# A change to a kernel

A Trainium2 kernel in raw Bass. Each change is traced through the code before it is run; then its result is given, and at the end why.

## The inputs

The reference program's inputs, by name, type and shape:

~~~text
L0_attn_x: float32 [1, 4096, 256]
L0_attn_ln_w: float32 [256]
L0_attn_ln_b: float32 [256]
L0_attn_W_in: float32 [256, 768]
L0_attn_conv_w: float32 [384, 3]
L0_attn_A: float32 [16, 16]
L0_attn_Bm: float32 [16, 384]
L0_attn_Cm: float32 [384, 16]
L0_attn_W_out: float32 [384, 256]
L0_ffn_sim_matrix: float32 [256, 16]
L0_ffn_gates: float32 [16]
L0_ffn_q_proj: float32 [16, 256, 128]
L0_ffn_k_proj: float32 [16, 256, 128]
L0_ffn_v_proj: float32 [16, 256, 128]
L0_ffn_o_proj: float32 [16, 128, 256]
L0_c: float32 [1, 256]
L0_wmod: float32 [256, 1536]
~~~

## The kernel

This version passes the check below. Parts that the changes do not touch are left out, as marked.

~~~python
from contextlib import ExitStack
import concourse.bass as bass
from concourse import mybir
F32 = mybir.dt.float32
F32R = mybir.dt.float32r
ALU = mybir.AluOpType
ACT = mybir.ActivationFunctionType
AX_X = mybir.AxisListType.X
def adaln_block_kernel(nc, x, ln_w, ln_b, w_in, conv_w, a_mat, a_mat_t, bm_t, cm_t, w_out,
                       sim, gates, q_proj, k_proj, v_proj, o_proj, cond, wmod, out):
    P = 128
    N, C = x.shape
# ... lines 13 to 15 left out
    S = a_mat.shape[0]
    TAPS = conv_w.shape[1]
    E, _, H = q_proj.shape
    BT = 512
    TT = BT // P
    NB = N // BT
    NT = N // P
    KG = N // BT
# ... lines 24 to 27 left out
    GT = BT * S // P
# ... lines 29 to 31 left out
    qk_dram = nc.dram_tensor("qk_scratch", (P, 2, N), F32).ap()
# ... lines 33 to 37 left out
    def upto(i, p, per, k=0):
        return i * (2 * per) + (p * per + k)
    def wait(eng, sem, value):
        if not isinstance(value, int) or value > 0:
            eng.wait_ge(sem, value)
    class Link:
# ... lines 44 to 48 left out
        def done(self, ins):
            ins.then_inc(self.sem, 1)
            self.n += 1
        def wait(self):
            self.eng.wait_ge(self.sem, self.base + self.n)
# ... lines 54 to 61 left out
    def following(i, p):
        return (i, 1) if p == 0 else (i + 1, 0)
    nc.disable_value_cache = True
    with ExitStack() as whole:
# ... lines 66 to 69 left out
        def sem(name):
            return whole.enter_context(nc.semaphore(name))
        sb = alloc(whole)
        ident = sb("ident", [P, P])
        ones_f = sb("ones_f", [P, P])
        ones_r = sb("ones_r", [1, P], F32R)
        modv = sb("modv", [P, 6, C])
        w_all = sb("w_all", [P, NT, E])
        inv_sum = sb("inv_sum", [P, TT, 1])
        mx = sb("mx", [P, TT, KG])
        ps = whole.enter_context(nc.psum_tensor("ps", [P, 8, 512], F32))
# ... lines 81 to 95 left out
        k_t = carve([N])
        v_all = carve([NT, H])
# ... lines 98 to 126 left out
        k_hi = memory_r[:, 0:N]
        q_hi = memory_r[:, N:N + 2 * BT].rearrange("p (q n) -> p q n", q=2)
# ... lines 129 to 167 left out
        acc = w_stage[:, 0:2 * H3].rearrange("p (a n) -> p a n", a=2)
        qk_st = w_stage[:, 2 * H3:2 * H3 + 4 * P].rearrange("p (a b n) -> p a b n", a=2, b=2)
# ... lines 170 to 222 left out
        u_ready = sem("u_ready")
        r_ready = sem("r_ready")
        bu_mm = sem("bu_mm")
# ... lines 226 to 236 left out
        x2_out = sem("x2_out")
# ... lines 238 to 249 left out
        xlo_ready = sem("xlo_ready")
# ... lines 251 to 254 left out
        w_ready = sem("w_ready")
        moe_mm = sem("moe_mm")
        moe_acc = sem("moe_acc")
        qk_mm = sem("qk_mm")
        qk_ready = sem("qk_ready")
        qk_out = [sem("qk_out0"), sem("qk_out1")]
        v_out = [sem("v_out0"), sem("v_out1")]
        kv_in = [sem(f"kv_in{g}") for g in range(NB)]
        q_in = sem("q_in")
        q_hi_ready = sem("q_hi_ready")
        k_hi_ready = sem("k_hi_ready")
        max_mm = sem("max_mm")
        max_red = sem("max_red")
# ... lines 268 to 270 left out
        MOE_BANKS, QK_BANK = 4, 7
        X0, X1, X2 = 4, 5, 6
        DVE_A, DVE_B, POOL_A, POOL_B = 4, 23, 2, 2
# ... lines 274 to 284 left out
        def tiles(i, p, t=0, n=1):
            return bass.ds(i * (2 * TT) + p * TT + t, n)
# ... lines 287 to 290 left out
        with nc.Block() as block:
            @block.sync
            def _(sp):
# ... lines 294 to 309 left out
                for dst, src in params:
                    sp.dma_start(dst, src).then_inc(params_in, 16)
# ... lines 312 to 339 left out
                def x2_store(i, p):
                    sp.wait_ge(x2_ready, upto(i, p, 1, 1))
                    sp.dma_start(tok_view(x2_dram)[:, tiles(i, p, 0, TT), :], x2).then_inc(x2_out, 16)
                def x_load(i, p):
                    sp.wait_ge(r_ready, upto(i, p, 1, 0))
                    sp.dma_start(xt, xv[:, tiles(i, p, 0, TT), :]).then_inc(x_in, 16)
# ... lines 346 to 355 left out
                def slot(i, p, ahead):
                    if ahead >= 2:
                        x_load(i + 1, p)
                    if ahead >= 1:
                        states_round(*following(i, p))
                        x2_store(*following(i, p))
# ... lines 362 to 368 stand in the diff
                                sp.wait_ge(xlo_ready, NB)
                                sp.wait_ge(w_ready, NB)
                                sp.wait_ge(moe_mm, (NB - 1) * STEPS)
                                sp.wait_ge(u_ready, NB)
                                sp.wait_ge(bu_mm, NB)
                            for n in range(2):
                                sp.wait_ge(qk_out[n], 16 * (g + 1) * TT // 2)
                                sp.wait_ge(v_out[n], 16 * (g + 1) * TT // 2)
                            sp.dma_start(k_t[:, g * BT:(g + 1) * BT], qk_dram[:, 1, g * BT:(g + 1) * BT]
                                         ).then_inc(kv_in[g], 16)
                            sp.dma_start(v_all[:, g * TT:(g + 1) * TT, :],
                                         v_dram.rearrange("(n p) h -> p n h", p=P)[:, g * TT:(g + 1) * TT, :]
                                         ).then_inc(kv_in[g], 16)
                            if g == 0:
                                sp.dma_start(q_st[:, 0], qk_dram[:, 0, 0:BT]).then_inc(q_in, 16)
                            if g == NB // 2:
                                sp.wait_ge(q_hi_ready, 1)
                                sp.dma_start(q_st[:, 1], qk_dram[:, 0, BT:2 * BT]).then_inc(q_in, 16)
                slots(sp, slot)
            @block.gpsimd
            def _(pool):
# ... lines 390 to 394 left out
                nc.gpsimd.memset(ones_f[:], 1.0).then_inc(pool_const, 1)
# ... lines 396 to 423 left out
                def residual(i, p):
                    pool.wait_ge(n2_ready, upto(i, p, 1, 1))
                    ga = modv[:, 2:3, :].to_broadcast([P, TT, C])
                    nc.gpsimd.tensor_tensor(hb, hb, ga, ALU.mult).then_inc(h_scaled, 1)
                    wait(pool, x2_out, upto(i, p, 16, 0))
                    wait(pool, h2_ready, upto(i, p, 1, 0))
                    pool.wait_ge(h_scaled, upto(i, p, 1, 1))
                    nc.gpsimd.tensor_tensor(x2, xt, hb, ALU.add).then_inc(r_ready, 1)
                def conv_out(i, p):
                    pool.wait_ge(csig_ready, upto(i, p, 1, 1))
                    nc.gpsimd.tensor_tensor(sg, sg, cv, ALU.mult).then_inc(u_ready, 1)
                def row_norms(i, p):
                    pool.wait_ge(sumsq_ready, upto(i, p, 1, 1))
                    wait(pool, w_ready, upto(i, p, 1, 0))
# ... lines 438 to 443 left out
                    nc.gpsimd.tensor_tensor(xt_lo[p], h2t, xt_hi[p].bitcast(F32), ALU.subtract
                                            ).then_inc(xlo_ready, 1)
# ... lines 446 to 464 left out
            def _(act):
# ... lines 466 to 471 left out
                nc.scalar.copy(win_hi, win).then_inc(win_hi_ready, 1)
                nc.scalar.copy(cm_parts[:], cm_ld).then_inc(cm_hi_ready, 1)
                act.wait_ge(mod_mm, 1)
                nc.scalar.copy(modv[:, 3], ps[:, X1, C:2 * C])
                nc.scalar.copy(modv[:, 2], ps[:, X1, 0:C]).then_inc(mod_copied, 1)
                def split_w(e0, e1):
                    for e in range(e0, e1):
                        act.wait_ge(w_in_sem[e % W_BUFS], 16 * 3 * (e // W_BUFS + 1))
                        nc.scalar.copy(w_hi[:, :, e], w_staged[e % W_BUFS]).then_inc(w_hi_ready, 1)
# ... lines 481 to 489 left out
                def project_out(i, p, first=False):
                    wait(act, conv_ready, upto(i, p, 1, 0))
                    wait(act, u_ready, upto(i, p, 1, 0))
# ... lines 493 to 496 left out
                    else:
                        nc.scalar.copy(data[:, :, 0:TAPS - 1], data[:, :, BT:BT + TAPS - 1]).then_inc(halo_ready, 1)
                        act.wait_ge(halo_ready, upto(i, p, 1, 0))
                    for f in range(2 * FI):
                        act.wait_ge(proj_mm, upto(i, p, 2 * FI, f + 1))
                        src = ps[:, X0 + (f + 2) % 3, :]
                        if f < FI:
                            nc.scalar.copy(data[:, f, TAPS - 1:], src)
                            nc.scalar.mul(cv[:, f], src, cw[:, f, TAPS - 1:TAPS]).then_inc(proj_evac, 1)
                        else:
                            if f == FI:
                                wait(act, out_mm, upto(i, p, 1, 0))
                            nc.scalar.activation(gy[:, f - FI], src, ACT.Sigmoid).then_inc(proj_evac, 1)
                def conv_sigmoid(i, p):
                    act.wait_ge(conv_ready, upto(i, p, 1, 1))
                    wait(act, bu_mm, upto(i, p, 1, 0))
                    act.wait_ge(ht_lo_ready, upto(i, p, 1, 1))
                    nc.scalar.activation(sg, cv, ACT.Sigmoid).then_inc(csig_ready, 1)
                def bu_store(i, p):
                    act.wait_ge(bu_mm, upto(i, p, 1, 1))
                    wait(act, bu_out, upto(i, p, 16, 0))
                    nc.scalar.copy(bu[:], ps[0:S, X1, :]).then_inc(bu_ready, 1)
# ... lines 519 to 529 left out
                def x_parts(i, p):
                    act.wait_ge(h2_transposed, upto(i, p, 1, 1))
                    act.wait_ge(sumsq_ready, upto(i, p, 1, 1))
                    src = ps[:, X1:X1 + 2, :]
# ... lines 534 to 537 left out
                    nc.scalar.copy(xt_hi[p], src).then_inc(h2t_ready, 1)
                def exp(i, p):
                    act.wait_ge(shifted_ready, upto(i, p, 1, 1))
                    nc.scalar.activation(shifted[:], shifted[:], ACT.Exp).then_inc(exp_ready, 1)
                def evacuate(i, p, t):
                    act.wait_ge(qk_mm, upto(i, p, TT, t + 1))
                    wait(act, qk_out[t % 2], upto(i, p, 16 * TT // 2, 16 * (t // 2)))
                    nc.scalar.copy(qk_st[:, t % 2], ps[:, QK_BANK, 0:2 * P].rearrange("p (a n) -> p a n", a=2)
                                   ).then_inc(qk_ready, 1)
                    act.wait_ge(qk_ready, upto(i, p, TT, t + 1))
# ... lines 548 to 553 stand in the diff
                conv_sigmoid(0, 0)
                split_w(3, 6)
                bu_store(0, 0)
                split_w(6, 9)
                def pieces(ahead, c, a, tile):
                    if ahead >= 2:
                        hidden(*a)
                    tile(0)
                    if ahead >= 2:
# ... lines 563 to 578 left out
                def slot(i, p, ahead):
                    if ahead:
                        pieces(ahead, following(i, p), (i + 1, p), lambda t: evacuate(i, p, t))
                    else:
                        act.wait_ge(q_in, 16)
                        act.wait_ge(moe_mm, (NB - 1) * STEPS)
                        nc.scalar.copy(q_hi[:, 0], q_st[:, 0]).then_inc(q_hi_ready, 1)
                        for t in range(TT):
                            for g in (2 * t, 2 * t + 1):
                                if g < NB - 1:
# ... lines 589 to 598 stand in the diff
                link, more = Link(dve, dve_a, DVE_A), Link(dve, dve_b, DVE_B)
                taps = Link(dve, conv_link, TAPS - 2)
                tt, tr, ts = nc.vector.tensor_tensor, nc.vector.tensor_reduce, nc.vector.tensor_scalar
                def split_w(e0, e1):
                    for e in range(e0, e1):
                        dve.wait_ge(w_hi_ready, e + 1)
                        tt(w_lo[:, :, e], w_staged[e % W_BUFS], w_hi[:, :, e].bitcast(F32), ALU.subtract
                           ).then_inc(w_lo_ready, 1)
                def stats(src, n, chain):
# ... lines 608 to 610 left out
                    chain.wait()
# ... lines 612 to 629 left out
                def norm_piece(n, i, p):
# ... lines 631 to 645 left out
                    else:
                        wait(dve, bu_mm, upto(i, p, 1, 0))
# ... lines 648 to 681 left out
                def gate_times_y(i, p):
                    dve.wait_ge(y_mm, upto(i, p, 1, 1))
                    dve.wait_ge(proj_evac, upto(i, p, 2 * FI, 2 * FI))
                    tt(gy, gy, ps[:, X0:X0 + FI, :], ALU.mult).then_inc(gy_ready, 1)
# ... lines 686 to 688 left out
                def x2_piece(n, i, p):
                    if n == 0:
# ... lines 691 to 693 left out
                        tt(x2, x2, out_ps, ALU.add).then_inc(x2_ready, 1)
# ... lines 695 to 699 left out
                    elif n == 2:
                        more.wait()
# ... lines 702 to 710 left out
                    else:
                        more.wait()
# ... lines 713 to 716 left out
                def route_piece(n, i, p):
# ... lines 718 to 778 left out
                    else:
                        link.wait()
                        nc.vector.tensor_copy(w_all[:, tiles(i, p, 0, TT), :], w_cur[:, p]).then_inc(w_ready, 1)
# ... lines 782 to 795 left out
                def max_piece(n):
                    g, t = divmod(n, TT)
                    dve.wait_ge(max_mm, n + 1)
                    tr(mx[:, t, g:g + 1], ps[:, X0 + n % 2, :], AX_X, ALU.max).then_inc(max_red, 1)
                def pow_copy(k):
                    dve.wait_ge(pow_mm, k)
                    nc.vector.tensor_copy(powers[:, k, pad:], ps[:, QK_BANK, 0:P])
                    nc.vector.tensor_copy(powers_t[:, k % 2], ps[:, QK_BANK, P:2 * P]).then_inc(pow_ready, 1)
# ... lines 804 to 826 left out
                ts(col_inv[:], ps[:, QK_BANK, 0:E], 1e-24, None, ALU.max).then_inc(col_ss, 1)
# ... lines 828 to 832 left out
                tt(win_lo, win, win_hi.bitcast(F32), ALU.subtract).then_inc(win_free, 1)
# ... lines 834 to 837 left out
                tt(xt_lo[1], ht, xt_hi[1].bitcast(F32), ALU.subtract).then_inc(ht_lo_ready, 1)
# ... lines 839 to 859 left out
                tt(sg, sg, cv, ALU.mult).then_inc(u_ready, 1)
# ... lines 861 to 865 left out
                tt(wout[:], wout[:], modv[:, 2:3, :].to_broadcast([P, FI, C]), ALU.mult).then_inc(wout_ready, 1)
# ... lines 867 to 888 left out
                def slot(i, p, ahead):
                    c, a = following(i, p), (i + 1, p)
                    dve.wait_ge(w_ready, upto(i, p, 1, 1))
                    for s in range(STEPS):
                        t, e = divmod(s, E)
                        dve.wait_ge(moe_mm, upto(i, p, STEPS, s + 1))
# ... lines 895 to 901 stand in the diff
                            nc.vector.scalar_tensor_tensor(out=dst, in0=src, scalar=w, in1=dst,
                                                           op0=ALU.mult, op1=ALU.add).then_inc(moe_acc, 1)
                        if ahead:
                            if s in DVE_PIECES:
                                kind, n = DVE_PIECES[s]
                                piece(n, kind, c, a, ahead)
# ... lines 908 to 917 left out
            def _(pe):
# ... lines 919 to 930 left out
                def next_power(k):
# ... lines 932 to 934 left out
                    nc.tensor.matmul(ps[:, QK_BANK, P:2 * P], m, mt, start=True, stop=True).then_inc(pow_mm, 1)
# ... lines 936 to 942 left out
                def project(f, i, p):
                    if f == 0:
                        pe.wait_ge(ht_lo_ready, upto(i, p, 1, 1))
                        wait(pe, x2_ready, upto(i, p, 1, 0))
                    wait(pe, proj_evac, upto(i, p, 2 * FI, f - 2))
                    cols = slice(f * P, (f + 1) * P)
                    for k in range(KC):
                        for n, (a, b) in enumerate(((win_hi, xt_hi), (win_hi, xt_lo), (win_lo, xt_hi))):
                            ins = nc.tensor.matmul(ps[:, X0 + (f + 2) % 3, :], a[:, k, cols], b[1 - p][:, k, :],
                                                   start=(k == 0 and n == 0), stop=(k == KC - 1 and n == 2))
                    ins.then_inc(proj_mm, 1)
                def input_term(i, p):
                    pe.wait_ge(u_ready, upto(i, p, 1, 1))
# ... lines 956 to 960 left out
                    ins.then_inc(bu_mm, 1)
                def carry_piece(i, p):
                    pe.wait_ge(w_ready, upto(i, p, 1, 0))
# ... lines 964 to 966 left out
                def scan_piece(k, i, p, first=False):
# ... lines 968 to 974 left out
                    src, dst = scan_s[k % 2], ps[:, X0, (k % 2) * GT:(k % 2 + 1) * GT]
# ... lines 976 to 1019 left out
                def max_piece(n):
                    g, t = divmod(n, TT)
                    if n == 0:
                        pe.wait_ge(q_hi_ready, 1)
                    pe.wait_ge(k_hi_ready, g + 1)
                    if n >= 2:
                        pe.wait_ge(max_red, n - 1)
                    nc.tensor.matmul(ps[:, X0 + n % 2, :], q_hi[:, 0, t * P:(t + 1) * P], k_hi[:, g * BT:(g + 1) * BT],
                                     start=True, stop=True).then_inc(max_mm, 1)
# ... lines 1029 to 1057 left out
                def slot(i, p, ahead):
                    c, a = following(i, p), (i + 1, p)
                    pe.wait_ge(xlo_ready, upto(i, p, 1, 1))
# ... lines 1061 to 1106 left out
        PB = 3
        pf = sb("pf", [P, PB, BT])
        p_hi = sb("p_hi", [P, PB, BT], F32R)
        p_lo = sb("p_lo", [P, PB, BT], F32R)
        p_sum = carve([2, BT], at=2 * N + 2 * BT)
        ot_hi = sb("ot_hi", [P, 2, BT], F32R)
        ot_lo = sb("ot_lo", [P, 2, BT], F32R)
        neg_max = sb("neg_max", [P, TT])
        neg_row = sb("neg_row", [1, 2, BT], F32R)
        w_out_s = sb("w_out_s", [P, 2, TT, E])
        y = carve([2, C], at=2 * N + 4 * BT)
        yo = carve([2, C], at=2 * N + 4 * BT + 2 * C)
        x2b = sb("x2b", [P, TT, C])
# ... lines 1120 to 1130 left out
        pf_ready = sem("pf_ready")
        p_hi_ready = sem("p_hi_ready")
        p_lo_ready = sem("p_lo_ready")
        p_summed = sem("p_summed")
        pv_mm = sem("pv_mm")
        sum_mm = sem("sum_mm")
        inv_sum_ready = sem("inv_sum_ready")
        w_out_ready = sem("w_out_ready")
        ot_hi_ready = sem("ot_hi_ready")
        ot_lo_ready = sem("ot_lo_ready")
        o_mm = sem("o_mm")
        y_acc = sem("y_acc")
# ... lines 1143 to 1154 stand in the diff
            start()
            body(0, 0, True, False)
            body(0, 1, False, False)
            with eng.Fori(1, NB // 2 - 1) as i:
                body(i, 0, False, False)
                body(i, 1, False, False)
            body(NB // 2 - 1, 0, False, False)
            body(NB // 2 - 1, 1, False, True)
            finish()
        with nc.Block() as block:
            @block.sync
            def _(sp):
# ... lines 1167 to 1169 left out
                def outputs(i, p):
                    wait(sp, yo_ready, upto(i, p, TT, 0))
                    sp.dma_start(x2b[:], tok_view(x2_dram)[:, tiles(i, p, 0, TT), :]).then_inc(x2_in, 16)
                    for t in range(TT):
                        sp.wait_ge(yo_ready, upto(i, p, TT, t + 1))
                        sp.dma_start(ov[:, tiles(i, p, t), :], yo[:, t % 2:t % 2 + 1, :]).then_inc(out_done[t % 2], 16)
# ... lines 1176 to 1180 left out
                for n in range(2):
                    sp.wait_ge(out_done[n], 16 * NB * TT // 2)
            @block.gpsimd
            def _(pool):
                def finish_tile(i, p, t):
                    pool.wait_ge(y_acc, upto(i, p, TT * E, (t + 1) * E))
                    wait(pool, out_done[t % 2], upto(i, p, 16 * TT // 2, 16 * (t // 2)))
                    nc.gpsimd.tensor_tensor(yo[:, t % 2], y[:, t % 2], modv[:, 5], ALU.mult).then_inc(yo_scaled, 1)
                    if t == 0:
                        pool.wait_ge(x2_in, upto(i, p, 16, 16))
                    pool.wait_ge(yo_scaled, upto(i, p, TT, t + 1))
                    nc.gpsimd.tensor_tensor(yo[:, t % 2], yo[:, t % 2], x2b[:, t], ALU.add).then_inc(yo_ready, 1)
                def body(i, p, first, last):
                    for j in range(NT):
                        pool.wait_ge(pf_ready, upto(i, p, NT, j + 1))
                        if j == 0:
                            wait(pool, sum_mm, upto(i, p, 1, -1))
                            apart(pool)
                            nc.gpsimd.tensor_copy(p_sum[:, p], pf[:, 0]).then_inc(p_summed, 1)
                        else:
                            pool.wait_ge(p_summed, upto(i, p, NT, j))
                            nc.gpsimd.tensor_tensor(p_sum[:, p], p_sum[:, p], pf[:, j % PB], ALU.add
                                                    ).then_inc(p_summed, 1)
                        if not first and j % PAIRS == LAG + 1 and j >= PAIRS:
                            finish_tile(*before(i, p), j // PAIRS - 1)
# ... lines 1206 to 1213 stand in the diff
                def load_q(i, p):
                    act.wait_ge(q_lo_ready, upto(i, p, 1, -1))
                    act.dma_start(q_st[:, p], qk_dram[:, 0, bass.ds(i * (2 * BT) + p * BT, BT)]).then_inc(q_in, 16)
                def split_q(i, p):
# ... lines 1218 to 1236 stand in the diff
                        if more and j == PB:
                            load_q(i + 1, p)
                        if first and j % 2 == 1 and j // 2 < NB - 2:
                            split_v(j // 2 + 2)
                        if first and j == O_FROM:
                            act.wait_ge(o_in, 16)
# ... lines 1243 to 1265 stand in the diff
                    dve.wait_ge(q_hi_ready, upto(i, p, 1, 1))
                    nc.vector.tensor_tensor(q_lo[:, p], q_st[:, p], q_hi[:, p].bitcast(F32), ALU.subtract
                                            ).then_inc(q_lo_ready, 1)
                def low_k(g):
                    dve.wait_ge(k_hi_ready, g + 1)
                    keys = slice(g * BT, (g + 1) * BT)
                    nc.vector.tensor_tensor(k_lo[:, keys], k_t[:, keys], k_hi[:, keys].bitcast(F32), ALU.subtract
                                            ).then_inc(k_lo_ready, 1)
                def low_v(g):
                    dve.wait_ge(v_hi_ready, g + 1)
                    keys = slice(g * TT, (g + 1) * TT)
                    nc.vector.tensor_tensor(v_lo[:, keys], v_all[:, keys], v_hi[:, keys].bitcast(F32), ALU.subtract
                                            ).then_inc(v_lo_ready, 1)
                def low_o(n):
                    dve.wait_ge(o_hi_ready, n + 1)
                    pair = slice(2 * n, 2 * n + 2)
                    nc.vector.tensor_tensor(o_lo[:, pair], o_stage[:, pair], o_hi[:, pair].bitcast(F32), ALU.subtract
                                            ).then_inc(o_lo_ready, 1)
# ... lines 1284 to 1290 stand in the diff
                    wait(dve, neg_mm, upto(i, p, 1, 0))
                    nc.vector.tensor_reduce(neg_max[:], mx[:], AX_X, ALU.max, negate=True).then_inc(neg_max_ready, 1)
                def start():
                    split_q(0, 0)
                    low_k(0)
                    for t in range(TT):
                        dve.wait_ge(max_mm, NT - TT + t + 1)
# ... lines 1298 to 1308 stand in the diff
                    t, pair = divmod(j, PAIRS)
                    dve.wait_ge(o_mm, upto(i, p, NT, j + 1))
                    for n in range(2):
                        e = 2 * pair + n
                        src, w = ps[:, Y_BANK + j % 2, n * C:(n + 1) * C], w_out_s[:, p, t, e:e + 1]
                        if e == 0:
                            wait(dve, yo_ready, upto(i, p, TT, t - 1))
                            nc.vector.tensor_scalar(y[:, t % 2], src, w, None, ALU.mult).then_inc(y_acc, 1)
                        else:
# ... lines 1318 to 1323 stand in the diff
                            (low_v if j % 2 else low_k)(j // 2 + 1)
                        if first and O_FROM < j <= O_FROM + E // 2:
                            low_o(j - O_FROM - 1)
# ... lines 1327 to 1351 stand in the diff
                def max_piece(i, p, j):
# ... lines 1353 to 1361 stand in the diff
                    wait(pe, neg_row_ready, upto(i, p, 1, 0))
                    for t in range(TT):
                        ins = nc.tensor.transpose(ps[0:1, NEG_BANK, t * P:(t + 1) * P], neg_max[:, t:t + 1], ident[:])
                    ins.then_inc(neg_mm, 1)
                def scores(i, p, j):
                    if j == 0:
                        pe.wait_ge(q_lo_ready, upto(i, p, 1, 1))
                        pe.wait_ge(neg_row_ready, upto(i, p, 1, 1))
                    wait(pe, p_hi_ready, upto(i, p, NT, j - 1))
                    keys, dst = slice(j * P, (j + 1) * P), ps[:, S_BANK + j % 2, :]
                    nc.tensor.matmul(dst, k_hi[:, keys], q_hi[:, p], start=True, stop=False)
                    nc.tensor.matmul(dst, k_hi[:, keys], q_lo[:, p], start=False, stop=False)
                    nc.tensor.matmul(dst, k_lo[:, keys], q_hi[:, p], start=False, stop=False)
                    nc.tensor.matmul(dst, ones_r[:], neg_row[:, p], start=False, stop=True).then_inc(s_mm, 1)
                def values(i, p, j):
                    if j == 0:
                        wait(pe, ot_lo_ready, upto(i, p, 1, -1))
                    pe.wait_ge(p_lo_ready, upto(i, p, NT, j + 1))
                    dst, buf = ps[:, O_BANK + p, :], j % PB
# ... lines 1381 to 1392 stand in the diff
                                               b[:, 2 * pair:2 * pair + 2].rearrange("p e c -> p (e c)"),
                                               start=(n == 0), stop=(n == 2))
                    ins.then_inc(o_mm, 1)
                def start():
                    pe.wait_ge(k_hi_ready, NB)
                    for t in range(TT):
                        nc.tensor.matmul(ps[:, MAX_BANK + t, :], q_hi[:, 0, t * P:(t + 1) * P], k_hi[:, N - BT:],
                                         start=True, stop=True).then_inc(max_mm, 1)
                    max_transposes(0, 0)
                def body(i, p, first, last):
                    for j in range(NT + LAG):
                        if first and j % TT == 0 and j < NT:
                            pe.wait_ge(k_lo_ready, j // TT + 1)
                        if first and j % TT == LAG:
                            pe.wait_ge(v_lo_ready, j // TT + 1)
# ... lines 1408 to 1431 stand in the diff
    import concourse.bacc as bacc
    from concourse.bass_utils import run_bass_kernel_spmd
    a = {name[3:]: np.asarray(value) for name, value in inputs.items()}
    n, c = a["attn_x"].shape[1:]
    by_column = lambda v: v.reshape(-1, 128).T
    laid = {
# ... lines 1438 to 1453 left out
~~~

## The check

Each version is built for the chip and then run in the instruction-level simulator with its race detector on. The run must end, and the outputs must be finite and agree with the reference within bounds. A version can fail by a data race, a semaphore race, a deadlock, NaN or inf, wrong values, a read of memory that it has not written, or a refusal by the build. The simulator fills memory that was never written with NaN and refuses most reads of bytes that still belong to an earlier tile.

## Change 1, to the kernel above

~~~diff
--- before.py
+++ after.py
@@ -362,7 +362,7 @@
                     if ahead >= 2:
                         scan_load(i + 1, p)
                     if ahead == 0:
-                        for g in range(NB):
+                        for g in range(NB - 1):
                             if g == 0:
                                 sp.wait_ge(h2t_ready, NB)
                                 sp.wait_ge(x2_out, 16 * NB)
@@ -548,6 +548,18 @@
                     cols = bass.ds(i * (2 * BT) + p * BT + t * P, P)
                     act.dma_start(qk_dram[:, :, cols], qk_st[:, t % 2]).then_inc(qk_out[t % 2], 16)
                     act.dma_start(v_dram[cols, :], acc[:, t % 2, 2 * H:]).then_inc(v_out[t % 2], 16)
+                def last_tile(t):
+                    tile, cols = NT - TT + t, slice(N - BT + t * P, N - BT + (t + 1) * P)
+                    act.wait_ge(qk_mm, tile + 1)
+                    act.wait_ge(qk_out[t % 2], 16 * (tile // 2))
+                    nc.scalar.copy(v_all[:, tile], acc[:, t % 2, 2 * H:])
+                    nc.scalar.copy(k_t[:, cols], ps[:, QK_BANK, P:2 * P])
+                    ins = nc.scalar.copy(k_hi[:, cols], ps[:, QK_BANK, P:2 * P])
+                    if t == TT - 1:
+                        ins.then_inc(k_hi_ready, 1)
+                    nc.scalar.copy(qk_st[:, t % 2, 0], ps[:, QK_BANK, 0:P]).then_inc(qk_ready, 1)
+                    act.wait_ge(qk_ready, tile + 1)
+                    act.dma_start(qk_dram[:, 0, cols], qk_st[:, t % 2, 0]).then_inc(qk_out[t % 2], 16)
                 split_w(0, 3)
                 hidden(0, 0)
                 project_out(0, 0, first=True)
@@ -589,10 +601,13 @@
                                     act.wait_ge(kv_in[g], 32)
                                     nc.scalar.copy(k_hi[:, g * BT:(g + 1) * BT], k_t[:, g * BT:(g + 1) * BT]
                                                    ).then_inc(k_hi_ready, 1)
-                            evacuate(i, p, t)
-                        for n in range(2):
-                            act.wait_ge(qk_out[n], 16 * NB * TT // 2)
-                            act.wait_ge(v_out[n], 16 * NB * TT // 2)
+                            if t == 0:
+                                act.wait_ge(x2_out, 16 * NB)
+                                act.wait_ge(xlo_ready, NB)
+                                act.wait_ge(w_ready, NB)
+                                act.wait_ge(u_ready, NB)
+                                act.wait_ge(bu_mm, NB)
+                            last_tile(t)
                 slots(act, slot)
             @block.vector
             def _(dve):
@@ -895,7 +910,10 @@
                         src, w, dst = ps[:, s % MOE_BANKS, 0:H3], w_cur[:, p, t, e:e + 1], acc[:, t % 2]
                         if e == 0:
                             wait(dve, qk_mm, upto(i, p, TT, t - 1))
-                            wait(dve, v_out[t % 2], upto(i, p, 16 * TT // 2, 16 * (t // 2)))
+                            if ahead or t < 2:
+                                wait(dve, v_out[t % 2], upto(i, p, 16 * TT // 2, 16 * (t // 2)))
+                            else:
+                                dve.wait_ge(qk_ready, NT - TT + t - 1)
                             ts(dst, src, w, None, ALU.mult).then_inc(moe_acc, 1)
                         else:
                             dve.wait_ge(moe_acc, upto(i, p, STEPS, s))
@@ -1143,12 +1161,34 @@
         yo_ready = sem("yo_ready")
         yo_scaled = sem("yo_scaled")
         x2_in = sem("x2_in")
+        tail_scaled = sem("tail_scaled")
+        tail_summed = sem("tail_summed")
+        tail_acc = sem("tail_acc")
+        tail_joined = sem("tail_joined")
         out_done = [sem("out_done0"), sem("out_done1")]
         S_BANK, MAX_BANK, O_BANK, Y_BANK, NEG_BANK = 0, 2, 3, 5, 7
+        MAX_BANKS = (MAX_BANK, NEG_BANK)
+        SUM_BANK = Y_BANK
+        MAX_AT, n = {}, 0
+        for j in range(NT):
+            MAX_AT[j] = [n + m for m in range(2 if j % 5 == 4 else 1) if n + m < NT]
+            n += len(MAX_AT[j])
+        MAX_DONE = max(j for j in range(NT) if MAX_AT[j]) + 1
         O_FROM = 2 * NB
         LAG = 2
         PAIRS = E // 2
         assert TT * PAIRS == NT and TT * KG == NT
+        ACT_PAIRS = (1, 3, 5)
+        act_part = p_sum[:, 0].rearrange("p (a c) -> p a c", a=2)
+        def by_act(j):
+            return j % PAIRS in ACT_PAIRS
+        def n_act(j):
+            return sum(by_act(m) for m in range(j))
+        def n_dve(j):
+            return j - n_act(j)
+        ADDS = 2 * len(ACT_PAIRS) - 1
+        def last_user(j):
+            return j - PB + 1 if j >= PB else max(m for m in range(NT) if m % PB == j) + 1 - NT
         def before(i, p):
             return (i - 1, 1) if p == 0 else (i, 0)
         def cycle(eng, start, body, finish):
@@ -1206,8 +1246,23 @@
                     if not first:
                         finish_tile(*before(i, p), TT - 1)
                 def finish():
-                    for t in range(TT):
-                        finish_tile(NB // 2 - 1, 1, t)
+                    done = 0
+                    for j in range(NT):
+                        if not by_act(j):
+                            continue
+                        t, a = j // PAIRS, n_act(j)
+                        halves = [pf[:, a % PB, n * C:(n + 1) * C] for n in range(2)]
+                        total = act_part[:, t % 2]
+                        pool.wait_ge(tail_scaled, a + 1)
+                        if j % PAIRS == ACT_PAIRS[0]:
+                            wait(pool, tail_joined, t - 1)
+                            nc.gpsimd.tensor_tensor(total, halves[0], halves[1], ALU.add).then_inc(tail_summed, 1)
+                            done += 1
+                        else:
+                            for n in range(2):
+                                pool.wait_ge(tail_summed, done)
+                                nc.gpsimd.tensor_tensor(total, total, halves[n], ALU.add).then_inc(tail_summed, 1)
+                                done += 1
                 cycle(pool, lambda: None, body, finish)
             @block.scalar
             def _(act):
@@ -1218,19 +1273,20 @@
                     act.wait_ge(q_in, upto(i, p, 16, 16))
                     nc.scalar.copy(q_hi[:, p], q_st[:, p]).then_inc(q_hi_ready, 1)
                 def split_v(g):
-                    act.wait_ge(kv_in[g], 32)
+                    if g < NB - 1:
+                        act.wait_ge(kv_in[g], 32)
                     nc.scalar.copy(v_hi[:, g * TT:(g + 1) * TT], v_all[:, g * TT:(g + 1) * TT]).then_inc(v_hi_ready, 1)
                 def max_row(i, p):
                     act.wait_ge(neg_mm, upto(i, p, 1, 1))
                     nc.scalar.copy(neg_row[:, p], ps[0:1, NEG_BANK, :]).then_inc(neg_row_ready, 1)
                 def start():
-                    last_keys = slice(N - BT, N)
-                    act.wait_ge(kv_in[NB - 1], 32)
-                    nc.scalar.copy(k_hi[:, last_keys], k_t[:, last_keys]).then_inc(k_hi_ready, 1)
                     split_q(0, 1)
                     split_v(0)
                     split_v(1)
                     max_row(0, 0)
+                    for n in range(2):
+                        act.wait_ge(qk_out[n], 16 * NB * TT // 2)
+                        act.wait_ge(v_out[n], 16 * (NB - 1) * TT // 2)
                 def body(i, p, first, last):
                     more = not last and not (isinstance(i, int) and i == NB // 2 - 1)
                     for j in range(NT):
@@ -1243,23 +1299,40 @@
                         if first and O_FROM <= j < O_FROM + E // 2:
                             pair = slice(2 * (j - O_FROM), 2 * (j - O_FROM) + 2)
                             nc.scalar.copy(o_hi[:, pair], o_stage[:, pair]).then_inc(o_hi_ready, 1)
+                        if not last and j == MAX_DONE + 2:
+                            max_row(*following(i, p))
                         act.wait_ge(s_mm, upto(i, p, NT, j + 1))
-                        wait(act, p_summed, upto(i, p, NT, j - PB + 1))
-                        wait(act, p_lo_ready, upto(i, p, NT, j - PB + 1))
-                        wait(act, pv_mm, upto(i, p, NT, j - PB + 1))
+                        wait(act, p_summed, upto(i, p, NT, last_user(j)))
+                        wait(act, p_lo_ready, upto(i, p, NT, last_user(j)))
+                        wait(act, pv_mm, upto(i, p, NT, last_user(j)))
                         buf = j % PB
                         nc.scalar.activation(pf[:, buf], ps[:, S_BANK + j % 2, :], ACT.Exp, scale=SCALE
                                              ).then_inc(pf_ready, 1)
                         nc.scalar.activation(p_hi[:, buf], ps[:, S_BANK + j % 2, :], ACT.Exp, scale=SCALE
                                              ).then_inc(p_hi_ready, 1)
-                    if not last:
-                        max_row(*following(i, p))
+                    if more:
+                        split_q(i + 1, p)
                     act.wait_ge(pv_mm, upto(i, p, NT, NT))
                     wait(act, o_mm, upto(i, p, NT, -NT))
                     nc.scalar.copy(ot_hi[:, p], ps[:, O_BANK + p, :]).then_inc(ot_hi_ready, 1)
-                    if more:
-                        split_q(i + 1, p)
-                cycle(act, start, body, lambda: None)
+                def finish():
+                    act.wait_ge(w_out_ready, NB)
+                    act.wait_ge(p_summed, NB * NT)
+                    act.wait_ge(p_lo_ready, NB * NT)
+                    for j in range(NT):
+                        if not by_act(j):
+                            continue
+                        t, a = j // PAIRS, n_act(j)
+                        act.wait_ge(o_mm, (NB - 1) * NT + j + 1)
+                        if a >= PB:
+                            before_it = a - PB + 1
+                            act.wait_ge(tail_summed, 2 * before_it - (before_it + len(ACT_PAIRS) - 1) // len(ACT_PAIRS))
+                        for n in range(2):
+                            e = 2 * (j % PAIRS) + n
+                            ins = nc.scalar.mul(pf[:, a % PB, n * C:(n + 1) * C],
+                                                ps[:, Y_BANK + j % 2, n * C:(n + 1) * C], w_out_s[:, 1, t, e:e + 1])
+                        ins.then_inc(tail_scaled, 1)
+                cycle(act, start, body, finish)
             @block.vector
             def _(dve):
                 def split_q(i, p):
@@ -1284,7 +1357,7 @@
                 def max_piece(i, p, j):
                     dve.wait_ge(max_mm, upto(i, p, NT, j + 1))
                     t, g = divmod(j, KG)
-                    nc.vector.tensor_reduce(mx[:, t, g:g + 1], ps[:, MAX_BANK, :], AX_X, ALU.max
+                    nc.vector.tensor_reduce(mx[:, t, g:g + 1], ps[:, MAX_BANKS[j % 2], :], AX_X, ALU.max
                                             ).then_inc(max_red, 1)
                 def max_all(i, p):
                     dve.wait_ge(max_red, upto(i, p, NT, NT))
@@ -1298,11 +1371,10 @@
                         nc.vector.tensor_reduce(mx[:, t, KG - 1:KG], ps[:, MAX_BANK + t, :], AX_X, ALU.max
                                                 ).then_inc(max_red, 1)
                     max_all(0, 0)
-                    split_q(0, 1)
                     low_v(0)
                 def low_part(i, p, j):
                     dve.wait_ge(p_hi_ready, upto(i, p, NT, j + 1))
-                    wait(dve, pv_mm, upto(i, p, NT, j - PB + 1))
+                    wait(dve, pv_mm, upto(i, p, NT, last_user(j)))
                     nc.vector.tensor_tensor(p_lo[:, j % PB], pf[:, j % PB], p_hi[:, j % PB].bitcast(F32),
                                             ALU.subtract).then_inc(p_lo_ready, 1)
                 def accumulate(i, p, j):
@@ -1318,6 +1390,17 @@
                             dve.wait_ge(y_acc, upto(i, p, TT * E, t * E + e))
                             nc.vector.scalar_tensor_tensor(out=y[:, t % 2], in0=src, scalar=w, in1=y[:, t % 2],
                                                            op0=ALU.mult, op1=ALU.add).then_inc(y_acc, 1)
+                def low_output(i, p):
+                    dve.wait_ge(ot_hi_ready, upto(i, p, 1, 1))
+                    nc.vector.tensor_tensor(ot_lo[:, p], ps[:, O_BANK + p, :], ot_hi[:, p].bitcast(F32),
+                                            ALU.subtract).then_inc(ot_lo_ready, 1)
+                def softmax_sums(i, p):
+                    dve.wait_ge(sum_mm, upto(i, p, 1, 1))
+                    nc.vector.reciprocal(inv_sum[:, :, 0], ps[:, SUM_BANK, 0:TT]).then_inc(inv_sum_ready, 1)
+                    dve.wait_ge(inv_sum_ready, upto(i, p, 1, 1))
+                    nc.vector.tensor_tensor(w_out_s[:, p], w_all[:, tiles(i, p, 0, TT), :],
+                                            inv_sum[:].to_broadcast([P, TT, E]), ALU.mult).then_inc(w_out_ready, 1)
+                    dve.wait_ge(w_out_ready, upto(i, p, 1, 1))
                 def body(i, p, first, last):
                     for j in range(NT + LAG):
                         if first and j // 2 < NB - 1:
@@ -1327,25 +1410,58 @@
                         if 1 <= j <= NT:
                             low_part(i, p, j - 1)
                         if not last and j < NT:
-                            max_piece(*following(i, p), j)
-                        if not first and j >= LAG:
-                            accumulate(*before(i, p), j - LAG)
-                    if not last:
-                        max_all(*following(i, p))
-                    dve.wait_ge(sum_mm, upto(i, p, 1, 1))
-                    nc.vector.reciprocal(inv_sum[:, :, 0], ps[:, MAX_BANK, 0:TT]).then_inc(inv_sum_ready, 1)
-                    dve.wait_ge(inv_sum_ready, upto(i, p, 1, 1))
-                    nc.vector.tensor_tensor(w_out_s[:, p], w_all[:, tiles(i, p, 0, TT), :],
-                                            inv_sum[:].to_broadcast([P, TT, E]), ALU.mult).then_inc(w_out_ready, 1)
-                    dve.wait_ge(ot_hi_ready, upto(i, p, 1, 1))
-                    nc.vector.tensor_tensor(ot_lo[:, p], ps[:, O_BANK + p, :], ot_hi[:, p].bitcast(F32),
-                                            ALU.subtract).then_inc(ot_lo_ready, 1)
-                    dve.wait_ge(w_out_ready, upto(i, p, 1, 1))
-                    if not last and not (isinstance(i, int) and i == NB // 2 - 1):
-                        split_q(i + 1, p)
+                            for n in MAX_AT[j]:
+                                max_piece(*following(i, p), n)
+                            if j == MAX_DONE:
+                                max_all(*following(i, p))
+                            if j == MAX_DONE + 1:
+                                split_q(*following(i, p))
+                        if not first:
+                            if j == 0:
+                                low_output(*before(i, p))
+                            if j == 1:
+                                softmax_sums(*before(i, p))
+                            if j >= LAG:
+                                accumulate(*before(i, p), j - LAG)
                 def finish():
+                    i, p = NB // 2 - 1, 1
+                    low_output(i, p)
+                    softmax_sums(i, p)
+                    chain = 0
+                    def join(t, chain):
+                        dve.wait_ge(tail_summed, (t + 1) * ADDS)
+                        dve.wait_ge(tail_acc, chain)
+                        nc.vector.tensor_tensor(y[:, t % 2], y[:, t % 2], act_part[:, t % 2], ALU.add
+                                                ).then_inc(tail_joined, 1)
+                        dve.wait_ge(tail_joined, t + 1)
+                        dve.wait_ge(out_done[t % 2], 16 * ((NT - TT + t) // 2))
+                        nc.vector.tensor_tensor(yo[:, t % 2], y[:, t % 2], modv[:, 5], ALU.mult).then_inc(yo_scaled, 1)
+                        if t == 0:
+                            dve.wait_ge(x2_in, 16 * NB)
+                        dve.wait_ge(yo_scaled, NT - TT + t + 1)
+                        nc.vector.tensor_tensor(yo[:, t % 2], yo[:, t % 2], x2b[:, t], ALU.add).then_inc(yo_ready, 1)
                     for j in range(NT):
-                        accumulate(NB // 2 - 1, 1, j)
+                        if by_act(j):
+                            continue
+                        t, pair = divmod(j, PAIRS)
+                        dve.wait_ge(o_mm, (NB - 1) * NT + j + 1)
+                        for n in range(2):
+                            e = 2 * pair + n
+                            src, w = ps[:, Y_BANK + j % 2, n * C:(n + 1) * C], w_out_s[:, 1, t, e:e + 1]
+                            if e == 0:
+                                if t < 2:
+                                    dve.wait_ge(yo_ready, NT - TT)
+                                else:
+                                    dve.wait_ge(yo_scaled, NT - TT + t - 1)
+                                nc.vector.tensor_scalar(y[:, t % 2], src, w, None, ALU.mult).then_inc(tail_acc, 1)
+                            else:
+                                dve.wait_ge(tail_acc, chain)
+                                nc.vector.scalar_tensor_tensor(out=y[:, t % 2], in0=src, scalar=w, in1=y[:, t % 2],
+                                                               op0=ALU.mult, op1=ALU.add).then_inc(tail_acc, 1)
+                            chain += 1
+                        if pair == 2 and t:
+                            join(t - 1, chain)
+                    join(TT - 1, chain)
                 cycle(dve, start, body, finish)
             @block.tensor
             def _(pe):
@@ -1353,9 +1469,8 @@
                     t, g = divmod(j, KG)
                     if j == 0:
                         pe.wait_ge(q_hi_ready, upto(i, p, 1, 1))
-                        wait(pe, inv_sum_ready, upto(i, p, 1, -1))
-                    wait(pe, max_red, upto(i, p, NT, j))
-                    nc.tensor.matmul(ps[:, MAX_BANK, :], q_hi[:, p, t * P:(t + 1) * P], k_hi[:, g * BT:(g + 1) * BT],
+                    wait(pe, max_red, upto(i, p, NT, j - 1))
+                    nc.tensor.matmul(ps[:, MAX_BANKS[j % 2], :], q_hi[:, p, t * P:(t + 1) * P], k_hi[:, g * BT:(g + 1) * BT],
                                      start=True, stop=True).then_inc(max_mm, 1)
                 def max_transposes(i, p):
                     pe.wait_ge(neg_max_ready, upto(i, p, 1, 1))
@@ -1381,12 +1496,24 @@
                     nc.tensor.matmul(dst, v_hi[:, j], p_hi[:, buf], start=(j == 0), stop=False)
                     nc.tensor.matmul(dst, v_lo[:, j], p_hi[:, buf], start=False, stop=False)
                     nc.tensor.matmul(dst, v_hi[:, j], p_lo[:, buf], start=False, stop=(j == NT - 1)).then_inc(pv_mm, 1)
-                def project(i, p, j):
+                def sums(i, p):
+                    pe.wait_ge(p_summed, upto(i, p, NT, NT))
+                    wait(pe, y_acc, upto(i, p, TT * E, 0))
+                    for t in range(TT):
+                        ins = nc.tensor.matmul(ps[:, SUM_BANK, t:t + 1], p_sum[:, p, t * P:(t + 1) * P],
+                                               ones_f[:, 0:1], start=True, stop=True)
+                    ins.then_inc(sum_mm, 1)
+                def project(i, p, j, tail=False):
                     t, pair = divmod(j, PAIRS)
                     if j == 0:
                         pe.wait_ge(ot_lo_ready, upto(i, p, 1, 1))
-                        pe.wait_ge(w_out_ready, upto(i, p, 1, 1))
-                    wait(pe, y_acc, upto(i, p, TT * E, 2 * (j - 1)))
+                        pe.wait_ge(inv_sum_ready, upto(i, p, 1, 1))
+                    if tail:
+                        if j >= 2:
+                            wait(pe, tail_acc, 2 * n_dve(j - 1))
+                            wait(pe, tail_scaled, n_act(j - 1))
+                    else:
+                        wait(pe, y_acc, upto(i, p, TT * E, 2 * (j - 1)))
                     rows, dst = slice(t * P, (t + 1) * P), ps[:, Y_BANK + j % 2, :]
                     for n, (a, b) in enumerate(((ot_hi, o_hi), (ot_hi, o_lo), (ot_lo, o_hi))):
                         ins = nc.tensor.matmul(dst, a[:, p, rows],
@@ -1408,24 +1535,22 @@
                         if j < NT:
                             scores(i, p, j)
                         if not last and j < NT:
-                            max_piece(*following(i, p), j)
+                            for n in MAX_AT[j]:
+                                max_piece(*following(i, p), n)
+                            if j == MAX_DONE + 1:
+                                max_transposes(*following(i, p))
+                        if not first and j == 1:
+                            sums(*before(i, p))
                         if not first and j >= LAG:
                             project(*before(i, p), j - LAG)
                         if j >= LAG:
                             values(i, p, j - LAG)
-                    if not last:
-                        max_transposes(*following(i, p))
-                        pe.wait_ge(max_red, upto(*following(i, p), NT, NT))
-                    pe.wait_ge(p_summed, upto(i, p, NT, NT))
-                    for t in range(TT):
-                        ins = nc.tensor.matmul(ps[:, MAX_BANK, t:t + 1], p_sum[:, p, t * P:(t + 1) * P],
-                                               ones_f[:, 0:1], start=True, stop=True)
-                    ins.then_inc(sum_mm, 1)
                     if first:
                         pe.wait_ge(o_lo_ready, E // 2)
                 def finish():
+                    sums(NB // 2 - 1, 1)
                     for j in range(NT):
-                        project(NB // 2 - 1, 1, j)
+                        project(NB // 2 - 1, 1, j, tail=True)
                 cycle(pe, start, body, finish)
 def kernel(**inputs):
     import numpy as np
~~~

### Trace

**Step 1. Hunks.**
- SP: the `kv_in` loop becomes `range(NB - 1)`.
- ACT block 1: the new `last_tile` writes `v_all`, `k_t`, `k_hi` and `qk_st`. It replaces `evacuate` in the last slot, and the final `qk_out`/`v_out` waits move to block 2.
- DVE block 1: a `qk_ready` wait replaces `v_out` for t ≥ 2 of the last slot.
- Block 2 adds four tail semaphores, `MAX_BANKS = (2, 7)`, `SUM_BANK = 5`, `MAX_AT`, `last_user` and `act_part` (aliasing `p_sum[:, 0]`).
- Pool `finish` sums ACT products. ACT moves `max_row` and `split_q` and gains a `finish`.
- DVE moves `split_q`, `max_all`, `low_output` and `softmax_sums`, and gains a tail.
- PE gains `sums`, alternates max banks and moves `max_transposes`.

**Step 2. Sizes.** TT = 4. `act_part` splits 512 into 2 × C, so C = 256. The loop over `2 * t, 2 * t + 1` covers eight groups, which fits NB = 8, NT = 32, PAIRS = 8, E = 16. `MAX_AT` has two pieces at j = 4, 9, 14, 19, 24. n reaches 30 after j = 24, piece 30 falls at j = 25 and piece 31 at j = 26. So MAX_DONE = 27. `last_user` gives −1, 0, −2 for j = 0, 1, 2, matching last users 30, 31, 29.

**Step 3. `last_tile` against `acc`.** The DVE rewrites `acc[:, t % 2]` at t = 2 after `qk_ready >= 29`. The `qk_st` copy of t = 0 raises that value, and it is issued after the `acc` read. The Trainium skill, "PSUM — Partial Sum Buffer", states that the ScalarE queue is strict FIFO, but here the increment rides on a later instruction than the read. The same holds for `k_hi_ready`, which sits on the `k_hi` copy of t = 3 only. The read of `acc` is covered by `qk_mm >= tile + 1` if that matmul follows `moe_acc`; those lines are left out. `v_all` and `k_t` are written behind the five waits at t == 0. SP's `h2t_ready` wait is an ACT-produced value. `qk_out` still totals 16·16 per parity, and `v_out` totals 16·14, as the new `start` expects.

**Step 4. `split_v(7)` and `low_k(7)`.** `split_v(7)` reads `v_all` written by ACT in block 1 with no wait of its own. Many semaphore waits on PE results that follow ACT's later ones lie between (`neg_mm`, `s_mm`). `low_k(7)` waits `k_hi_ready >= 8`, carried by the copy issued after the last `k_t` copy.

**Step 5. Bank 7 shared by max pieces and the transposes.** Does piece 1 of block b+1, issued at j = 1 of body b, overwrite bank 7 before `max_row` of block b reads it? `scores` at j = 0 waits `neg_row_ready >= b + 1`, raised by that `max_row`, and precedes the piece. In the other direction, the transposes at j = 28 wait `neg_max_ready`, which follows `max_red >= 32(b + 2)` in `max_all`. Piece n waits `max_red >= base + n − 1`, so piece n − 2 on the same bank has been read. For b+1 = 1, n = 0 the value is 31, while DVE `start` reads bank 2 at its t = 0, count 29 if block 1 leaves 28. Banks 3–5 are read up to count 32, and `max_transposes(0, 0)` in PE `start` is already behind those reads.

**Step 6. DVE `split_q` moved to j = 28.** In body 0 it makes `q_lo[:, 1]` and raises `q_lo_ready` to 2. ACT's `load_q(1, 0)` at j = 3 of body 0 waits `upto(1, 0, 1, -1) = 1`, which `split_q(0, 0)` meets. In body 1, `load_q(1, 1)` waits 2, met at j = 28 of body 0. In body 1 the DVE writes `q_lo[:, 0]`, last read by the scores of body 0. It waits `q_hi_ready >= 3`, raised by ACT at the end of body 0 after `s_mm >= 32`.

**Step 7. ACT `split_q(i + 1, p)` moved before the `pv_mm` wait.** It overwrites `q_hi[:, p]`. Its readers are the scores (closed by `s_mm`), the max pieces (earlier PE matmuls, which complete in program order) and the DVE `split_q` (closed through `load_q`'s `q_lo_ready` wait and `q_in`).

**Step 8. `sums` into bank 5.** For block b it runs at j = 1 of body b+1 and waits `y_acc >= 64b`, which covers all accumulates of block b−1, done by j = 33 of body b. For b = 0 the wait is skipped. Bank 5 was last read in DVE `start`, ordered by `neg_max_ready`. `project` j = 0 writes bank 5 only after `inv_sum_ready >= b + 1`, so the reciprocal has read it. The four `start=True` matmuls are single groups and lose no data. Is there a cycle? The DVE at j = 1 runs `low_part(0)`, a max piece, then waits `sum_mm`. The PE's `scores(1)` waits `p_hi_ready >= base`, piece 1 waits `max_red >= base`, and `sums` waits `p_summed` of the previous body. ACT j = 1 waits `pv_mm >= base`. All are met from earlier work. The Pool's `sum_mm >= b − 1` guard on `p_sum[:, p]` still names block b−2.

**Step 9. `inv_sum` rewrite.** The next reciprocal follows the `w_out_ready` wait on the same engine. `w_out_s[:, p]` readers of block b−2 are covered through `sum_mm` after `y_acc`.

**Step 10. Tail, PE.** `project(j)` waits `tail_acc >= 2·n_dve(j − 1)` and `tail_scaled >= n_act(j − 1)`, which cover every reader up to j − 2. At j = 3, n_act(2) = 1 frees bank 6 from ACT. Tail j = 0, 1 have no wait, but `sums` waited `y_acc >= 448`.

**Step 11. Tail, ACT and Pool.** With a = 3, before_it = 1 and the wait is 2 − 1 = 1. With a = 4 it is 4 − 1 = 3, with a = 5 it is 5 = ADDS, and with a = 6 it is 8 − 2 = 6. These match the Pool's counts of 1, 2, 2 adds per tile. Earlier `pf` readers are closed by `p_summed` and `p_lo_ready >= 256`. `act_part` overwrites `p_sum[:, 0]` of block 6, read by `sums` long before, ordered through `w_out_ready` and `tail_scaled`. Reuse at t waits `tail_joined >= t − 1`. `scalar.mul` with a pointer scalar from PSUM to SBUF has the form of the existing `cw` multiply.

**Step 12. Tail, DVE.** `join(0)` at j = 10 needs `tail_summed >= 5`, which comes from ACT pairs 1, 3, 5, already projected. For t = 2, e = 0 the wait is `yo_scaled >= 29`, from `join(0)`. `yo_ready >= 28` comes from the Pool's last `finish_tile`, and `out_done` at 16·14 closes `yo` reuse. `x2_in >= 128` needs SP's `yo_ready >= 28`. Producers of `yo_scaled` and `yo_ready` switch from Pool to DVE only after value 28 was awaited. The final `join(3)` waits chain = 40 = 2·20.

**Step 13. Weighing.** No counted wait is unreachable, and each bank reuse traced in block 2 closes on a printed line. The riskiest accesses are the `acc` read in `last_tile`, released by `qk_ready` on a later ACT instruction, and the bank 7 sharing, closed by `neg_row_ready` in `scores`. The five waits at t == 0 depend on aliasing in lines left out. The forecast is a pass, with a data race as the main alternative.

Verdict before the run: it passes the check (chance of passing: 66 in 100).

### Result

The version passed the check.

## Why change 1 passed

A near version failed with a data race:

~~~text
RaceCondition: Single-core race (core 0)
WRITE(pf) without proper synchronization with prior op READ(pf) which is Pool instruction #162, but this WRITE is only synchronized with Pool instructions through #161.
Prior Instruction I-10674 :  PL TensorTensor wait:S[p_summed]>=30 out=[dt.float32@memory_set+9216:[[12032, 128], [1, 512]]] in=[dt.float32@memory_set+9216:[[12032, 128], [1, 512]], dt.float32@pf_set:[[1536, 128], [1, 512]]] op=AluOpType.add  update:S[p_summed]++1
[cut]
~~~

From that version to this one:

~~~diff
--- before.py
+++ after.py
@@ -1188,4 +1188,6 @@
             return j - n_act(j)
         ADDS = 2 * len(ACT_PAIRS) - 1
+        def last_user(j):
+            return j - PB + 1 if j >= PB else max(m for m in range(NT) if m % PB == j) + 1 - NT
         def before(i, p):
             return (i - 1, 1) if p == 0 else (i, 0)
@@ -1301,7 +1303,7 @@
                             max_row(*following(i, p))
                         act.wait_ge(s_mm, upto(i, p, NT, j + 1))
-                        wait(act, p_summed, upto(i, p, NT, j - PB + 1))
-                        wait(act, p_lo_ready, upto(i, p, NT, j - PB + 1))
-                        wait(act, pv_mm, upto(i, p, NT, j - PB + 1))
+                        wait(act, p_summed, upto(i, p, NT, last_user(j)))
+                        wait(act, p_lo_ready, upto(i, p, NT, last_user(j)))
+                        wait(act, pv_mm, upto(i, p, NT, last_user(j)))
                         buf = j % PB
                         nc.scalar.activation(pf[:, buf], ps[:, S_BANK + j % 2, :], ACT.Exp, scale=SCALE
@@ -1373,5 +1375,5 @@
                 def low_part(i, p, j):
                     dve.wait_ge(p_hi_ready, upto(i, p, NT, j + 1))
-                    wait(dve, pv_mm, upto(i, p, NT, j - PB + 1))
+                    wait(dve, pv_mm, upto(i, p, NT, last_user(j)))
                     nc.vector.tensor_tensor(p_lo[:, j % PB], pf[:, j % PB], p_hi[:, j % PB].bitcast(F32),
                                             ALU.subtract).then_inc(p_lo_ready, 1)
~~~

The tightest place is the ring of `PB = 3` buffers (`pf`, `p_hi`, `p_lo`) at a block boundary. `buf = j % PB` restarts at 0 in each block, and NT = 32 is not a multiple of 3, so buffer 0 was last used at j = 30, buffer 1 at 31, buffer 2 at 29. The rule, from the code: the write at j must wait for the count raised by that buffer's last reader, unless another wait already covers it. `j - PB + 1` gives base − 2 at j = 0, which is 30 in the second block, one short of the Pool add at j = 30. `last_user(0) = -1` gives 31.

The message fits: the prior READ(pf) carries `wait:S[p_summed]>=30`, the add at j = 30, on `pf` with no offset, and the write is synchronized only through Pool #161, not #162. The message is cut before it names the writer. In the printed code it is ACT's `Exp` into `pf[:, 0]` at j = 0 of the second block, since the only other write of `pf`, in ACT's `finish`, waits `p_summed >= NB * NT`.

The kernel before the change used the short count too. There the PE waited `p_summed >= upto(i, p, NT, NT)` at the end of each body, ahead of the next `scores` and `s_mm`. Moving that wait into `sums`, at j == 1 of the next body, removed the cover. `wait(act, p_summed, upto(i, p, NT, last_user(j)))` restores it. A run on the chip: not run.

The trace in hindsight. The forecast was right. Step 2 decided it: `last_user` = −1, 0, −2 for last users 30, 31, 29 recounts correctly. The trace did not link this to the end-of-body `p_summed` wait that moved into `sums`, and step 13 ranked other accesses as riskiest. Step 3's totals of 16·16 for `qk_out` and 16·14 for `v_out` recount to 256 and 224, the values that `start` waits for. Steps 3, 5 and 13 rested on left-out lines: `qk_mm` after `moe_acc`, `max_red` at 28 after block 1, the aliasing behind the five waits. The pass settles those, and the increments on later ACT instructions, for the simulator only.

To carry over. When a full-count wait at the end of a loop body is moved later, recount the reuse waits of every ring indexed `j % PB` that restarts each block: if the trip count is not a multiple of `PB`, the first `PB` trips must wait for each buffer's true last reader, unless another wait still covers it.
